# A change to a kernel

A Trainium2 kernel in raw Bass. Each change is traced through the code before it is run; then its result is given, and at the end why.

## The inputs

The reference program's inputs, by name, type and shape:

~~~text
x: float32 [16, 256, 256]
ctx_768: float32 [16, 120, 192]
mask_BxS_bf1: bool [16, 256]
mask_BxS2_bf1: bool [16, 120]
L0_xattn_Wq: float32 [256, 512]
L0_xattn_Wk: float32 [192, 512]
L0_xattn_Wv: float32 [192, 512]
L0_xattn_Wo: float32 [512, 256]
L0_xattn_bo: float32 [256]
L0_ffn_weight: float32 [256, 256]
L0_ffn_bias: float32 [256]
L1_xattn_w_q: float32 [256, 256]
L1_xattn_b_q: float32 [256]
L1_xattn_w_k: float32 [192, 256]
L1_xattn_b_k: float32 [256]
L1_xattn_w_v: float32 [192, 256]
L1_xattn_b_v: float32 [256]
L1_xattn_w_o: float32 [256, 256]
L1_xattn_b_o: float32 [256]
L1_ffn_gate_w: float32 [16, 256]
L1_ffn_expert_w: float32 [16, 256, 256]
L1_ffn_expert_b: float32 [16, 256]
L2_xattn_Wq: float32 [256, 1024]
L2_xattn_Wk: float32 [192, 1024]
L2_xattn_Wv: float32 [192, 1024]
L2_xattn_Wout: float32 [1024, 256]
L2_xattn_bout: float32 [256]
L2_ffn_ternary_weight: int32 [256, 256]
L2_ffn_bias: float32 [256]
L2_ffn_act_scale: float32 []
L3_xattn_Wq: float32 [256, 128]
L3_xattn_Wk: float32 [192, 128]
L3_xattn_Wv: float32 [192, 256]
L3_xattn_W_film_in: float32 [256, 512]
L3_xattn_b_film_in: float32 [512]
L3_xattn_W_film_out: float32 [256, 512]
L3_xattn_b_film_out: float32 [512]
L3_xattn_g_norm_in: float32 [256]
L3_xattn_b_norm_in: float32 [256]
L3_xattn_g_norm_out: float32 [256]
L3_xattn_b_norm_out: float32 [256]
L3_xattn_g_ffn: float32 [256]
L3_xattn_b_ffn: float32 [256]
L3_xattn_W1: float32 [256, 1024]
L3_xattn_b1: float32 [1024]
L3_xattn_W2: float32 [1024, 256]
L3_xattn_b2: float32 [256]
L3_xattn_log_dt: float32 [256]
L3_xattn_A_re: float32 [256, 64]
L3_xattn_A_im: float32 [256, 64]
L3_xattn_C_re: float32 [256, 64]
L3_xattn_C_im: float32 [256, 64]
L3_xattn_D_skip: float32 [256]
L3_xattn_mod_gate: float32 []
L3_ffn_Wr: float32 [8, 256]
L3_ffn_Wqkv: float32 [8, 256, 384]
L3_ffn_Wo: float32 [8, 128, 256]
~~~

## The kernel

This version passes the check below. Parts that the changes do not touch are left out, as marked.

~~~python
from contextlib import ExitStack
import numpy as np
import concourse.bass as bass
from concourse import mybir
F32 = mybir.dt.float32
BF16 = mybir.dt.bfloat16
F32R = mybir.dt.float32r
I32 = mybir.dt.int32
U32 = mybir.dt.uint32
U8 = mybir.dt.uint8
ALU = mybir.AluOpType
ACT = mybir.ActivationFunctionType
AX = mybir.AxisListType
P = 128
B, S, D = 16, 256, 256
NCTX, DC = 120, 192
# ... lines 17 to 19 left out
CP = DC // 2
# ... lines 21 to 31 left out
        self.sem, self.base = sem, 0
    def count(self, n):
        return self.base + n + 1
class Chain:
    def __init__(self, eng, sem):
        self.eng, self.sem, self.n = eng, sem, 0
# ... lines 38 to 41 left out
    def restart_always(self):
        self.eng.sem_clear(self.sem)
        self.n = 0
# ... lines 45 to 82 left out
        self.psum = ctx.enter_context(nc.psum_tensor("psum", [P, 8, 512], F32))
# ... lines 84 to 140 left out
def place_states(nc, w, ctx):
    w.held["states"] = ctx.enter_context(nc.sbuf_tensor("ssm_states", [P, len(STATE_PARTS), HALF_D], F32))
def place_powers(nc, w, ctx):
    w.held["powers"] = ctx.enter_context(nc.sbuf_tensor("powers", [P, DK, TILES * P], F32))
    w.held["spare"] = ctx.enter_context(nc.sbuf_tensor("spare", [P, SPARE], F32))
def state(w, name, upto=None):
    first = STATE_AT[name]
    if upto is None:
# ... lines 149 to 281 left out
def attention_and_int8_stage(nc, w, ctx):
# ... lines 283 to 297 left out
    ctx_t = sb("ctx_t", [CP, 2, B, NCTX])
    ctx_b = sb("ctx_b", [CP, 2, NCTX])
# ... lines 300 to 329 left out
    sig = w.counter
# ... lines 331 to 333 left out
    ctx_copied, k_psum, k_ready, v_psum, v_ready = (
        sig(n) for n in ("ctx_copied", "k_psum", "k_ready", "v_psum", "v_ready"))
    xn_ready, xn_t_psum, xn_t_ready = sig("xn_ready"), sig("xn_t_psum"), sig("xn_t_ready")
    q_psum, q_ready = sig("q_psum"), sig("q_ready")
    scores_psum, shifted, exped = sig("scores_psum"), sig("shifted"), sig("exped")
# ... lines 339 to 365 left out
    with nc.allow_non_contiguous_dma(reason="rows of a weight for each part"), nc.Block() as block:
        @block.sync
        def _(sp):
# ... lines 369 to 372 left out
            ctx_rows = io["ctx_t"].rearrange("(k p) b j -> p k b j", p=CP)
            for k in range(2):
                sp.dma_start(ctx_t[:, k, 0:FIRST_CTX, :], ctx_rows[:, k, 0:FIRST_CTX, :]).then_inc(keys_loaded.sem, 16)
# ... lines 376 to 383 left out
            for k in range(2):
                sp.dma_start(ctx_t[:, k, FIRST_CTX:B, :], ctx_rows[:, k, FIRST_CTX:B, :]).then_inc(ctx_loaded.sem, 16)
# ... lines 386 to 392 left out
        def _(pool):
            chain = Chain(pool, w.chains["pool"])
            def turn(t, s, batch, exists):
                if s == 0:
                    chain.restart_always()
                if s == 0 and exists(4):
                    if exists(2):
                        pool.wait_ge(v_psum.sem, v_psum.count(batch + 1))
                    pool.tensor_copy(ctx_b[:, :, :], ctx_t[:, :, batch + 2, :]).then_inc(ctx_copied.sem, 1)
# ... lines 402 to 426 left out
            chain.restart_always()
        @block.vector
        def _(dve):
# ... lines 430 to 450 left out
            def turn(t, s, batch, exists):
                if s == 0:
                    chain.restart_always()
# ... lines 454 to 512 left out
            chain.restart_always()
# ... lines 514 to 565 left out
        def _(pe):
# ... lines 567 to 576 left out
            def turn(t, s, batch, exists):
# ... lines 578 to 604 left out
                if s == 0 and exists(4):
                    pe.wait_ge(ctx_copied.sem, ctx_copied.count(batch + 2))
                    for m in range(parts):
                        for k in range(2):
                            last = pe.matmul(w.psum[:, k_bank, m * NCTX:(m + 1) * NCTX],
                                             wk[:, k, m * P:(m + 1) * P], ctx_b[:, k, :],
                                             start=(k == 0), stop=(k == 1))
                    last.then_inc(k_psum.sem, 1)
                if s == 1 and exists(3):
                    for k in range(2):
                        last = pe.matmul(w.psum[0:NCTX, v_bank, 0:inner], ctx_b[:, k, :], wv[:, k, :],
# ... lines 616 to 664 left out
    w.advance(**{name: B for name in ("ctx_copied", "k_psum", "k_ready", "v_psum", "v_ready")})
# ... lines 666 to 672 left out
def narrow_heads_stage(tag, q_w, k_w, v_w, o_w, o_b, q_b, k_b, v_b):
# ... lines 674 to 681 left out
    def place(nc, w, ctx):
# ... lines 683 to 690 left out
        ctx_t = sb("ctx_t", [CP, 2, B, NCTX])
        bq = sb("bq", [P, parts])
        bk = sb("bk", [P, parts])
        w.held[tag] = (wq, wk, wv, wo, bo, bv, ctx_t, bq, bk, 16 * 9)
    def issue(sp, w):
        io = w.io
        wq, wk, wv, wo, bo, bv, ctx_t, bq, bk, _ = w.held[tag]
# ... lines 698 to 706 left out
        sp.dma_start(ctx_t[:, :, :, :],
                     io["ctx_t"].rearrange("(k p) b j -> p k b j", p=CP)).then_inc(loaded.sem, 16)
    def stage(nc, w, ctx):
        def sb(name, shape, dt=F32):
            return ctx.enter_context(nc.sbuf_tensor(f"{tag}_{name}", shape, dt))
        wq, wk, wv, wo, bo, bv, ctx_t, bq, bk, all_loaded = w.held[tag]
# ... lines 713 to 718 left out
        ctx_b = sb("ctx_b", [CP, 2, NCTX])
# ... lines 720 to 732 left out
        sig = w.counter
        ctx_copied, k_psum, k_ready, v_psum, v_ready = (
            sig(n) for n in ("ctx_copied", "k_psum", "k_ready", "v_psum", "v_ready"))
        xn_ready, xn_t_psum, xn_t_ready = sig("xn_ready"), sig("xn_t_psum"), sig("xn_t_ready")
        q_psum, q_ready = sig("q_psum"), sig("q_ready")
        scores_psum, shifted, exped = sig("scores_psum"), sig("shifted"), sig("exped")
# ... lines 739 to 763 left out
        with nc.Block() as block:
# ... lines 765 to 768 left out
            def _(pool):
# ... lines 770 to 772 left out
                def turn(t, s, batch, exists):
                    if s == 0:
                        chain.restart_always()
                    if s == 1 and exists(3):
                        if exists(1):
                            pool.wait_ge(v_psum.sem, v_psum.count(batch + 1))
                        pool.tensor_copy(ctx_b[:, :, :], ctx_t[:, :, batch + 2, :]).then_inc(ctx_copied.sem, 1)
# ... lines 780 to 800 left out
                chain.restart_always()
            @block.vector
            def _(dve):
# ... lines 804 to 822 left out
                def turn(t, s, batch, exists):
                    if s == 0:
                        chain.restart_always()
# ... lines 826 to 850 left out
                chain.restart_always()
# ... lines 852 to 907 left out
            def _(pe):
# ... lines 909 to 916 left out
                def turn(t, s, batch, exists):
# ... lines 918 to 942 left out
                    if s == 1 and exists(3):
                        pe.wait_ge(ctx_copied.sem, ctx_copied.count(batch + 2))
                        if exists(1):
                            pe.wait_ge(prob_t_ready.sem, prob_t_ready.count((t + 1) * groups + 1))
                        for m in range(parts):
                            for k in range(2):
                                last = pe.matmul(kv_cols[:, m * NCTX:(m + 1) * NCTX], wk[:, k, m * P:(m + 1) * P],
                                                 ctx_b[:, k, :], start=(k == 0), stop=(k == 1))
                        last.then_inc(k_psum.sem, 1)
                    if s == 0 and exists(2):
                        if exists(1):
                            pe.wait_ge(prob_t_ready.sem, prob_t_ready.count((t + 1) * groups + 1))
                        for k in range(2):
                            last = pe.matmul(kv_cols[0:NCTX, :], ctx_b[:, k, :], wv[:, k, :], start=(k == 0),
# ... lines 957 to 1010 left out
        w.advance(**{name: B for name in ("ctx_copied", "k_psum", "k_ready", "v_psum", "v_ready")})
# ... lines 1012 to 1021 left out
def place_experts(nc, w, ctx):
    w.held["experts"] = ctx.enter_context(nc.sbuf_tensor("moe_we", [P, DK, EXPERTS, D], F32))
# ... lines 1024 to 1070 left out
def experts_stage(nc, w, ctx):
# ... lines 1072 to 1090 left out
    sig = w.counter
# ... lines 1092 to 1098 left out
    with nc.Block() as block:
        @block.gpsimd
        def _(pool):
# ... lines 1102 to 1108 left out
            with pool.Fori(0, B) as i:
                chain.restart_always()
                for s in range(LANES):
                    prepare(i * LANES + s + 1, 1 - s)
            chain.restart_always()
        @block.vector
        def _(dve):
# ... lines 1116 to 1167 left out
            chain.restart_always()
            with dve.Fori(0, B - 1) as i:
                chain.restart_always()
                for s in range(LANES):
                    tile(i * LANES + s, s, True)
            chain.restart_always()
            for s in range(LANES):
                tile(TILES - LANES + s, s, s == 0)
            chain.restart_always()
# ... lines 1177 to 1248 left out
def global_attention_stage(nc, w, ctx):
# ... lines 1250 to 1265 left out
    ctx_room = sb("ctx_t", [P, 2, KEYS])
    ctx_t = ctx_room[0:CP, :, :]
# ... lines 1268 to 1285 left out
    sig = w.counter
# ... lines 1287 to 1292 left out
    scores_psum, bias_ready, exped = sig("scores_psum"), sig("shifted"), sig("exped")
# ... lines 1294 to 1311 left out
    with nc.Block() as block:
        @block.sync
        def _(sp):
            sp.dma_start(ctx_t[:, :, :], io["ctx_t"].rearrange("(k p) b j -> p k (b j)", p=CP)
# ... lines 1316 to 1323 left out
        def _(pool):
            chain = Chain(pool, w.chains["pool"])
            chain.restart_always()
# ... lines 1327 to 1335 left out
            chain.restart_always()
        @block.vector
        def _(dve):
            chain = Chain(dve, w.chains["dve"])
            chain.restart_always()
# ... lines 1341 to 1364 left out
            chain.restart_always()
# ... lines 1366 to 1391 left out
        def _(pe):
            for i in range(B):
# ... lines 1394 to 1401 left out
                if i in KEYS_BEHIND:
# ... lines 1403 to 1406 left out
                    for k in range(2):
                        last = pe.matmul(w.psum[:, c, 0:chunk], wk[:, k, :], ctx_t[:, k, c * chunk:(c + 1) * chunk],
# ... lines 1409 to 1423 left out
    with nc.Block() as block:
# ... lines 1425 to 1441 left out
        def _(pool):
            chain = Chain(pool, w.chains["pool"])
            chain.restart_always()
# ... lines 1445 to 1454 left out
            chain.restart_always()
            far_powers(pool, w, chain, ctx_room)
            chain.restart_always()
        @block.vector
        def _(dve):
# ... lines 1460 to 1495 left out
            def head(h, first, last):
                chain.restart_always()
# ... lines 1498 to 1525 left out
            chain.restart_always()
# ... lines 1527 to 1533 left out
            chain.restart_always()
# ... lines 1535 to 1595 left out
        def _(pe):
# ... lines 1597 to 1602 left out
            def keys(h, c, free):
                if c == 0:
                    pe.wait_ge(kv_loaded.sem, kv_loaded.base + 32 * h + 32)
                if free is not None:
                    pe.wait_ge(exped.sem, exped.count(free + c))
                for k in range(2):
                    last = pe.matmul(w.psum[:, c, 0:chunk], wk[:, k, :], ctx_t[:, k, c * chunk:(c + 1) * chunk],
                                     start=(k == 0), stop=(k == 1))
                last.then_inc(k_psum.sem, 1)
            def values(h, s, bank):
                for e, a in enumerate(shares[s]):
                    for k in range(2):
                        last = pe.matmul(w.psum[:, bank, e * dim:(e + 1) * dim], ctx_t[:, k, a * P:(a + 1) * P],
# ... lines 1616 to 1622 left out
            def scores(n, par, j, new_keys=None, fresh=False):
# ... lines 1624 to 1626 left out
                for c in range(chunks):
                    if new_keys is not None and j == 0:
# ... lines 1629 to 1740 left out
def ternary_and_spectrum_stage(nc, w, ctx):
# ... lines 1742 to 1761 left out
    sig = w.counter
# ... lines 1763 to 1778 left out
    with nc.allow_non_contiguous_dma(reason="biases by partition"), nc.Block() as block:
# ... lines 1780 to 1790 left out
        def _(pool):
            chain = Chain(pool, w.chains["pool"])
            chain.restart_always()
# ... lines 1794 to 1810 left out
        def _(dve):
            chain = Chain(dve, w.chains["dve"])
            chain.restart_always()
# ... lines 1814 to 1951 left out
def place_selective(nc, w, ctx):
# ... lines 1953 to 1956 left out
    w.held["selective"] = {
# ... lines 1958 to 1964 left out
        "vision_u8": keep("vision_u8", [P, B, NCTX], U8), "ctx_t": keep("ctx_t", [CP, 2, B, NCTX])}
def issue_selective(sp, w):
# ... lines 1967 to 1970 left out
    sp.dma_start(held["ctx_t"][:, :, :, :],
                 io["ctx_t"].rearrange("(k p) b j -> p k b j", p=CP)).then_inc(loaded.sem, 16)
# ... lines 1973 to 1986 left out
def selective_stage(nc, w, ctx):
# ... lines 1988 to 1994 left out
    text_u8, vision_u8, ctx_t, g_ffn, b_ffn = (held[n] for n in ("text_u8", "vision_u8", "ctx_t", "g_ffn", "b_ffn"))
# ... lines 1996 to 2005 left out
        return flat.rearrange(f"p ({' '.join(names)}) -> p {' '.join(names)}",
                              **{c: n for c, n in zip(names[1:], shape[2:])})
    rows_high = sb("rows_high", [2, D], F32R)
    row_parts = sb("row_parts", [P, D], F32R)
    is_low = sb("is_low", [2, 1])
    ones_r = sb("ones_r", [P, P], F32R)
    text = sb("text", [P, TILES])
    vision = sb("vision", [P, B, NCTX])
    ctx_b = sb("ctx_b", [CP, 2, NCTX])
    k_t = sb("k_t", [P, NCTX])
    wv_t = sb("wv_t", [P, DK, 2, CP])
    v_film = sb("v_film", [CP, 2, 4 * D])
    ctx_film = [sb(f"ctx_film{n}", [NCTX + 1, 4 * D]) for n in range(2)]
    q_t = sb("q_t", [P, LANES, P])
    top = sb("top", [P, heads, LANES])
    best = sb("best", [P, heads, LANES, 8])
    total = sb("total", [P, heads, LANES])
    mean = sb("mean", [P, LANES, NCTX])
    mean_t = sb("mean_t", [NCTX + 1, LANES, P])
    hid = reused(0, [P, HT, LANES, P])
    film = hid.rearrange("p (n k x) l t -> p n k (x l t)", n=2, k=DK)
    u_in = [reused(0, [P, LANES, D]) for _ in range(2)]
    scale_out = [reused(0, [P, LANES, D]) for _ in range(2)]
    prod = [reused(1, [P, DK, D]) for _ in range(4)]
    spectrum = reused(1, [P, 2 * DK, D])
    shift_out = reused(1, [P, LANES, D])
    xl = [reused(2, [P, LANES, D]) for _ in range(2)]
    xt_base = [reused(2, [P, LANES, D]) for _ in range(2)]
    mods_in = reused(2, [P, LANES, 2 * D])
    score = reused(2, [P, heads, LANES, NCTX])
    rest = reused(2, [P, heads, LANES, NCTX])
    y = reused(2, [P, LANES, D])
    xt = reused(2, [P, LANES, D])
    h = reused(2, [P, LANES, D])
    h_t = reused(2, [P, DK, LANES, P])
    xl_t = reused(2, [P, DK, LANES, P])
    norms = {half: (sb(f"stats_{half}", [P, LANES, 6]), sb(f"mean_var_{half}", [P, LANES, 2]),
                    sb(f"rstd_{half}", [P, LANES]), sb(f"offset_{half}", [P, LANES])) for half in "ab"}
    rstd_of_normed = [sb(f"rstd_of_normed{n}", [P, LANES]) for n in range(2)]
    minus_one = sb("minus_one", [P, LANES])
    sig = w.counter
    loaded, late_loaded = sig("selective_loaded"), sig("late_weights_loaded")
    all_loaded = 16 * 16
    rows_ready, b1_psum, w1_ready = sig("rows_ready"), sig("b1_psum"), sig("w1_ready")
    film_loaded, v_psum, v_ready = sig("rest_loaded"), sig("v_psum"), sig("v_ready")
    all_film_loaded = film_loaded.base + 16 * 8
    once = ("ctx_copied", "kv_ready", "kv_copied", "xl_ready", "xl_t_psum", "xl_t_ready", "q_psum", "q_ready",
            "scores_half", "scores_psum", "scores_kept", "struck", "exped", "mean_ready", "mean_t_psum", "mean_t_ready",
            "stats_a", "rstd_a", "rstd_normed", "u_base", "yn_ready", "film_in_psum", "film_in_ready", "film_out_psum", "film_out_ready", "u_ready", "base_ready",
            "y_psum", "xt_made", "h_ready", "h_t_psum", "h_t_ready", "ffn_psum", "ffn_kept", "x_biased", "x_updated")
    twice = ("ctx_film_psum", "ctx_film_ready", "freq_psum", "spec_ready", "stats_b", "rstd_b")
    four_times = ("hid_psum", "hid_ready")
    def need(eng, name, n):
# ... lines 2059 to 2067 stand in the diff
        for n in range(B - 4, B + 1):
            iteration((n + 3, (n + 3) % 2) if n + 3 < B else None, (n + 2, n % 2) if n + 2 < B else None,
                      (n + 1, (n + 1) % 2) if n + 1 < B else None, (n, n % 2) if n < B else None, n - 1)
    def scale_rows(pool, chain, half, n):
        _, mean_var, r, offset = norms[half]
        need(pool, f"stats_{half}", n)
        pool.tensor_tensor(offset[:, :], mean_var[:, :, 0], minus_one[:, :], ALU.mult)
        chain.link(pool.tensor_tensor(r[:, :], mean_var[:, :, 1], w.eps[:, :], ALU.add))
        chain.link(pool.tensor_tensor(r[:, :], r[:, :], w.neg_half[:, :], ALU.pow))
        pool.tensor_tensor(offset[:, :], offset[:, :], r[:, :], ALU.mult).then_inc(sig(f"rstd_{half}").sem, 1)
    def scale_normed_rows(pool, chain, p):
        _, mean_var, r, _ = norms["a"]
        r2 = rstd_of_normed[p][:, :]
        chain.link(pool.tensor_tensor(r2, mean_var[:, :, 1], r[:, :], ALU.mult))
        chain.link(pool.tensor_tensor(r2, r2, r[:, :], ALU.mult))
        chain.link(pool.tensor_tensor(r2, r2, w.eps[:, :], ALU.add))
        pool.tensor_tensor(r2, r2, w.neg_half[:, :], ALU.pow).then_inc(sig("rstd_normed").sem, 1)
    def both_tiles(i):
        return w.x_res[:, bass.ds(i * LANES, LANES), :]
    with nc.Block() as block:
        @block.sync
        def _(sp):
            io = w.io
            for n, end in enumerate(("in", "out")):
                sp.dma_start(film[:, n, :, :], io[f"L3_xattn_W_film_{end}"].rearrange("(k p) n -> p k n", p=P)
                             ).then_inc(film_loaded.sem, 16)
                for p in range(2):
                    sp.dma_start(ctx_film[p][NCTX:NCTX + 1, FILM_AT[f"film_{end}"]],
                                 io[f"L3_xattn_b_film_{end}"].partition_broadcast(1)).then_inc(film_loaded.sem, 16)
            for s in range(LANES):
                sp.dma_start(mean_t[NCTX:NCTX + 1, s, :], io["upto"][0:1, :]).then_inc(film_loaded.sem, 16)
        @block.gpsimd
# ... lines 2100 to 2109 stand in the diff
                if done is not None:
                    scale_rows(pool, chain, "b", 2 * done + 1)
                if M:
                    i, p = M
                    need(pool, "xl_ready", i - 1)
                    scale_rows(pool, chain, "a", i)
                    need(pool, "u_base", i - 2)
                    scale_normed_rows(pool, chain, p)
                if now:
                    i, p = now
                    scale_rows(pool, chain, "b", 2 * i)
                    need(pool, "xl_ready", i)
                    pool.tensor_tensor(both_tiles(i), both_tiles(i),
                                       rows["b_norm_out"][:, :].unsqueeze(1).to_broadcast([P, LANES, D]),
                                       ALU.add).then_inc(sig("x_biased").sem, 1)
                if F:
                    i, p = F
                    need(pool, "u_base", i)
                    need(pool, "film_in_ready", i)
                    chain.link(pool.tensor_tensor(u_in[p], u_in[p], mods_in[:, :, 0:D], ALU.mult))
                    pool.tensor_tensor(u_in[p], u_in[p], mods_in[:, :, D:2 * D],
                                       ALU.add).then_inc(sig("u_ready").sem, 1)
                    need(pool, "film_out_ready", i)
                    need(pool, "xt_made", i - 2)
                    pool.tensor_tensor(xt_base[p], xl[p], shift_out, ALU.add).then_inc(sig("base_ready").sem, 1)
            over_iterations(pool, iteration)
            chain.restart_always()
        @block.vector
        def _(dve):
            chain = Chain(dve, w.chains["dve"])
            link = chain.link
# ... lines 2141 to 2147 stand in the diff
            def prepare_bias():
                dve.tensor_scalar(is_low[:, :], w.ident[0:2, 1:2], -1.0, None, ALU.mult)
                dve.tensor_copy(ones_r[:, :], w.ones[:, :])
                dve.memset(row_parts[:, :].bitcast(F32), 0.0)
                link(dve.tensor_copy(rows_high[:, :], bias_rows[:, :]))
                dve.scalar_tensor_tensor(row_parts[0:2, :], rows_high[:, :].bitcast(F32), is_low[:, :],
                                         bias_rows[:, :], ALU.mult, ALU.add).then_inc(rows_ready.sem, 1)
                skip = rows["D_skip"][:, :].unsqueeze(1).to_broadcast([P, DK, D])
                dve.tensor_tensor(by_cos[:, :, :], by_cos[:, :, :], skip, ALU.add)
                link(dve.tensor_tensor(by_last[:, :, :], by_last[:, :, :], skip, ALU.add))
            def scale_w1():
                dve.wait_ge(b1_psum.sem, b1_psum.count(0))
                dve.tensor_tensor(b1[:, :], b1[:, :], w.psum[:, 7, 0:HT], ALU.add)
                for k in range(DK):
                    ins = dve.tensor_scalar(w1[:, k, :], w1[:, k, :], g_ffn[:, k:k + 1], None, ALU.mult)
                ins.then_inc(w1_ready.sem, 1)
            def stats(half, n, x):
                st, mean_var, _, _ = norms[half]
                for s in range(LANES):
                    ins = dve.bn_stats(st[:, s, :], x(s))
                link(ins)
                for s in range(LANES):
                    ins = dve.bn_aggr(mean_var[:, s, :], st[:, s, :])
                link(ins)
                dve.engine_nop().then_inc(sig(f"stats_{half}").sem, 1)
            def x_tile(i):
                return lambda s: w.x_res[:, i * LANES + s, :]
            def choose(i):
                lanes = [(hd, s) for hd in range(heads) for s in range(LANES)]
                for turn in range(top_k // 8):
                    src = score if turn == 0 else rest
                    for hd, s in lanes:
                        ins = dve.max(best[:, hd, s, :], src[:, hd, s, :])
                    link(ins)
                    for hd, s in lanes:
                        ins = dve.match_replace(rest[:, hd, s, :], best[:, hd, s, :], src[:, hd, s, :], STRUCK)
                    link(ins)
                    if turn == 0:
                        link(dve.tensor_scalar(top[:, :, :], best[:, :, :, 0], -scale, None, ALU.mult))
                        dve.engine_nop().then_inc(sig("struck").sem, 1)
            def average(i):
                need(dve, "exped", i)
                link(dve.scalar_tensor_tensor(score, rest, STRUCK, score, ALU.is_equal, ALU.mult))
                link(dve.tensor_reduce(total[:, :, :], score, AX.X, ALU.add))
                link(dve.reciprocal(total[:, :, :], total[:, :, :]))
                link(dve.tensor_tensor(total[:, :, :], total[:, :, :],
                                       text[:, bass.ds(i * LANES, LANES)].unsqueeze(1)
                                       .to_broadcast([P, heads, LANES]), ALU.mult))
                need(dve, "mean_t_psum", i - 1)
                for s in range(LANES):
                    ins = dve.tensor_scalar(mean[:, s, :], score[:, 0, s, :], total[:, 0, s:s + 1], None, ALU.mult)
                link(ins)
                for hd in range(1, heads):
                    for s in range(LANES):
                        ins = dve.scalar_tensor_tensor(mean[:, s, :], score[:, hd, s, :], total[:, hd, s:s + 1],
                                                       mean[:, s, :], ALU.mult, ALU.add)
                    link(ins)
                dve.engine_nop().then_inc(sig("mean_ready").sem, 1)
            def iteration(M, T, F, now, done):
                chain.restart_always()
                x_cos = w.psum[:, 4, :].rearrange("p (k d) -> p k d", d=D)
                x_sin = w.psum[:, 5, :].rearrange("p (k d) -> p k d", d=D)
                if done is not None:
                    need(dve, "ffn_psum", done)
                    link(dve.tensor_tensor(xt, w.psum[:, 4:6, 0:D], xt, ALU.add))
                    dve.engine_nop().then_inc(sig("ffn_kept").sem, 1)
                    stats("b", 2 * done + 1, lambda s: xt[:, s, :])
                if M:
# ... lines 2216 to 2221 stand in the diff
                    need(dve, "y_psum", i - 1)
                    dve.tensor_tensor(prod[0], x_cos, by_cos[:, :, :], ALU.mult)
                    dve.tensor_tensor(prod[2], x_cos, by_sin[:, :, :], ALU.mult)
                    need(dve, "freq_psum", 2 * i + 1)
                    link(dve.tensor_tensor(prod[1], x_sin, by_sin[:, :, :], ALU.mult))
                    dve.tensor_tensor(spectrum[:, 0:DK, :], prod[0], prod[1],
                                      ALU.subtract).then_inc(sig("spec_ready").sem, 1)
                    link(dve.tensor_tensor(prod[3], x_sin, by_last[:, :, :], ALU.mult))
                    dve.tensor_tensor(spectrum[:, DK:2 * DK, :], prod[2], prod[3],
                                      ALU.add).then_inc(sig("spec_ready").sem, 1)
                if T:
                    i, p = T
                    need(dve, "freq_psum", 2 * (i - 2) + 1)
                    need(dve, "xl_ready", i)
                    need(dve, "rstd_normed", i)
                    for s in range(LANES):
                        ins = dve.scalar_tensor_tensor(u_in[p][:, s, :], xl[p][:, s, :], rstd_of_normed[p][:, s:s + 1],
                                                       rows["g_norm_in"][:, :], ALU.mult, ALU.mult)
# ... lines 2240 to 2245 stand in the diff
                                           ALU.mult))
                    need(dve, "x_biased", done)
                    dve.tensor_tensor(both_tiles(done), both_tiles(done), y, ALU.add).then_inc(sig("x_updated").sem, 1)
                if now:
                    i, p = now
                    need(dve, "film_out_ready", i)
                    need(dve, "y_psum", i)
                    link(dve.tensor_tensor(xt, w.psum[:, 6:8, 0:D], scale_out[p], ALU.mult))
                    need(dve, "base_ready", i)
                    link(dve.tensor_tensor(xt, xt, xt_base[p], ALU.add))
                    dve.engine_nop().then_inc(sig("xt_made").sem, 1)
                    stats("b", 2 * i, lambda s: xt[:, s, :])
                if T:
                    i, p = T
                    need(dve, "scores_psum", i)
                    places = [P, 2, heads, NCTX]
                    link(dve.tensor_tensor(score.rearrange("p (k h) l j -> p k (h l) j", k=2),
                                           w.psum[:, 0:2, 0:4 * NCTX].rearrange("p k (x j) -> p k x j", j=NCTX),
                                           vision[:, i, :].unsqueeze(1).unsqueeze(1).to_broadcast(places), ALU.add))
# ... lines 2265 to 2275 stand in the diff
        def _(act):
            act.wait_ge(loaded.sem, all_loaded)
            def keep_v_film():
                act.wait_ge(v_psum.sem, v_psum.count(0))
                act.activation(wv_t[:, :, :, :], w.psum[:, 6, 0:DK * 2 * CP]
                               .rearrange("p (c k m) -> p c k m", c=DK, m=CP), ACT.Copy).then_inc(v_ready.sem, 1)
                for n in range(2):
                    for k in range(2):
                        act.wait_ge(v_psum.sem, v_psum.count(1 + 2 * n + k))
                        act.activation(v_film[:, k, n * 2 * D:(n + 1) * 2 * D], w.psum[0:CP, 4 + 2 * n + k, :],
                                       ACT.Copy).then_inc(v_ready.sem, 1)
            def keep_ctx_film(i, p, n):
                need(act, "ctx_film_psum", 2 * i + n)
                act.activation(ctx_film[p][0:NCTX, n * 2 * D:(n + 1) * 2 * D], w.psum[0:NCTX, 4 + n, :],
                               ACT.Copy).then_inc(sig("ctx_film_ready").sem, 1)
            def normalise(half, x, to):
                _, _, r, offset = norms[half]
                for s in range(LANES):
                    ins = act.activation(to[:, s, :], x(s), ACT.Identity, scale=r[:, s:s + 1], bias=offset[:, s:s + 1])
                return ins
            def iteration(M, T, F, now, done):
                if T:
                    i, p = T
                    need(act, "rstd_a", i)
                    need(act, "base_ready", i - 2)
                    normalise("a", lambda s: w.x_res[:, i * LANES + s, :], xl[p]).then_inc(sig("xl_ready").sem, 1)
                    need(act, "kv_ready", i)
                    act.activation(k_t[:, :], w.psum[:, 0, 0:NCTX], ACT.Copy).then_inc(sig("kv_copied").sem, 1)
                if F:
                    i, p = F
                    need(act, "mean_t_psum", i)
                    act.activation(mean_t[0:NCTX, :, :], w.psum[0:NCTX, 1, 0:LANES * P].rearrange(
                        "p (l t) -> p l t", t=P), ACT.Copy).then_inc(sig("mean_t_ready").sem, 1)
                if done is not None:
                    need(act, "rstd_b", 2 * done + 1)
                    normalise("b", lambda s: xt[:, s, :], y).then_inc(sig("yn_ready").sem, 1)
                if T:
                    i, p = T
                    need(act, "xl_t_psum", i)
                    act.activation(xl_t, w.psum[:, 1, :].rearrange("p (k l t) -> p k l t", k=DK, t=P),
                                   ACT.Copy).then_inc(sig("xl_t_ready").sem, 1)
                if T:
                    i, p = T
                    need(act, "q_psum", i)
                    act.activation(q_t[:, :, :], w.psum[:, 1, 0:LANES * P].rearrange("p (l t) -> p l t", t=P),
                                   ACT.Copy).then_inc(sig("q_ready").sem, 1)
                if T and isinstance(T[0], int) and T[0] == 0:
                    keep_v_film()
                if F:
                    i, p = F
                    need(act, "film_in_psum", i)
                    need(act, "u_ready", i - 1)
# ... lines 2328 to 2352 left out
                if now:
                    i, p = now
                    for c in range(4):
                        need(act, "hid_psum", i * 4 + c)
                        for m in range(2):
                            j = 2 * c + m
                            ins = act.activation(hid[:, j, :, :], w.psum[:, 4 + c, m * D:(m + 1) * D]
                                                 .rearrange("p (l t) -> p l t", t=P),
                                                 ACT.Gelu, bias=b1[:, j:j + 1])
                        ins.then_inc(sig("hid_ready").sem, 1)
                if F:
                    i, p = F
                    need(act, "film_out_psum", i)
                    need(act, "xt_made", i - 2)
                    act.activation(scale_out[p], w.psum[:, 2:4, 0:D], ACT.Identity, scale=gate[:, 0:1],
                                   bias=w.ones[:, 0:1])
                    need(act, "base_ready", i - 1)
                    act.activation(shift_out, w.psum[:, 2:4, D:2 * D], ACT.Copy,
                                   scale=gate[:, 0:1]).then_inc(sig("film_out_ready").sem, 1)
            over_iterations(act, iteration)
        @block.tensor
        def _(pe):
            pe.wait_ge(loaded.sem, all_loaded)
            def shift_b1():
                pe.wait_ge(late_loaded.sem, 16 * 4)
                for j in range(HT):
                    for k in range(DK):
                        last = pe.matmul(w.psum[:, 7, j:j + 1], w1[:, k, j * P:(j + 1) * P], b_ffn[:, k:k + 1],
                                         start=(k == 0), stop=(k == DK - 1))
                last.then_inc(b1_psum.sem, 1)
            def films(i, p, name):
                for s in range(LANES):
                    last = pe.matmul(w.psum[:, 2 + s, :], mean_t[:, s, :], ctx_film[p][:, FILM_AT[name]],
                                     start=True, stop=True)
                last.then_inc(sig(f"{name}_psum").sem, 1)
            def values_by_film():
                pe.wait_ge(film_loaded.sem, all_film_loaded)
                for c in range(DK):
                    for k in range(2):
                        at = (c * 2 + k) * CP
                        last = pe.transpose(w.psum[:, 6, at:at + CP], wv[:, k, c * P:(c + 1) * P], w.ident[0:CP, 0:CP])
                last.then_inc(v_psum.sem, 1)
                pe.wait_ge(v_ready.sem, v_ready.count(0))
                for n in range(2):
                    for k in range(2):
                        for c in range(DK):
                            last = pe.matmul(w.psum[0:CP, 4 + 2 * n + k, :], wv_t[:, c, k, :], film[:, n, c, :],
                                             start=(c == 0), stop=(c == DK - 1))
                        last.then_inc(v_psum.sem, 1)
                pe.wait_ge(v_ready.sem, v_ready.count(4))
            def ctx_by_film(i, n):
                for k in range(2):
                    last = pe.matmul(w.psum[0:NCTX, 4 + n, :], ctx_b[:, k, :], v_film[:, k, n * 2 * D:(n + 1) * 2 * D],
# ... lines 2406 to 2413 stand in the diff
                    need(pe, "ctx_copied", i)
                    for k in range(2):
                        last = pe.matmul(w.psum[:, 0, 0:NCTX], wk[:, k, :], ctx_b[:, k, :], start=(k == 0), stop=(k == 1))
                    last.then_inc(sig("kv_ready").sem, 1)
# ... lines 2418 to 2423 stand in the diff
                if now:
# ... lines 2425 to 2432 stand in the diff
                                             forward[:, s, f * P:(f + 1) * P], u_in[p][:, s, :],
                                             start=(s == 0), stop=(s == LANES - 1))
                        if f % 2 == 1:
                            last.then_inc(sig("freq_psum").sem, 1)
                if F:
                    need(pe, "mean_t_ready", F[0])
                if T:
                    i, p = T
                    need(pe, "kv_copied", i)
                    need(pe, "xl_ready", i)
                    for k in range(DK):
                        for s in range(LANES):
                            at = (k * LANES + s) * P
                            last = pe.transpose(w.psum[:, 1, at:at + P], xl[p][:, s, k * P:(k + 1) * P],
                                                w.ident[:, :])
                    last.then_inc(sig("xl_t_psum").sem, 1)
                if T:
                    i, p = T
                    need(pe, "xl_t_ready", i)
                    for k in range(DK):
                        last = pe.matmul(w.psum[:, 1, 0:LANES * P], wq[:, k, :], xl_t[:, k, :, :],
                                         start=(k == 0), stop=(k == DK - 1))
# ... lines 2455 to 2460 stand in the diff
                        for s in range(LANES):
                            last = pe.matmul(w.psum[:, 6 + s, 0:D], backward[:, f, s, :],
                                             spectrum[:, f, :], start=(f == 0), stop=(f == 3))
                    last.then_inc(sig("y_psum").sem, 1)
                if T:
                    i, p = T
                    need(pe, "q_ready", i)
                    for odd in range(2):
                        if odd:
                            need(pe, "scores_half", i)
                        for s in range(LANES):
                            for hd in (odd, 2 + odd):
                                part = slice(hd * dim, (hd + 1) * dim)
                                at = (odd * LANES + s) * NCTX
                                last = pe.matmul(w.psum[:, hd // 2, at:at + NCTX], q_t[part, s, :], k_t[part, :],
                                                 start=True, stop=True)
# ... lines 2477 to 2482 stand in the diff
                    need(pe, "ctx_film_ready", 2 * i + 1)
                    films(i, p, "film_in")
                if T and isinstance(T[0], int) and T[0] == 0:
                    values_by_film()
                if T:
                    ctx_by_film(T[0], 0)
                if now:
                    i, p = now
                    need(pe, "h_ready", i)
                    for k in range(DK):
                        for s in range(LANES):
                            at = (k * LANES + s) * P
                            last = pe.transpose(w.psum[:, 7, at:at + P], h[:, s, k * P:(k + 1) * P], w.ident[:, :])
                    last.then_inc(sig("h_t_psum").sem, 1)
                if T:
                    ctx_by_film(T[0], 1)
                if now:
                    i, p = now
                    need(pe, "h_t_ready", i)
                    for c in range(4):
                        if T and c < 2:
                            need(pe, "ctx_film_ready", 2 * T[0] + c)
                        for m in range(2):
                            j = 2 * c + m
                            for k in range(DK):
                                last = pe.matmul(w.psum[:, 4 + c, m * D:(m + 1) * D],
                                                 w1[:, k, j * P:(j + 1) * P], h_t[:, k, :, :],
                                                 start=(k == 0), stop=(k == DK - 1))
                        last.then_inc(sig("hid_psum").sem, 1)
                if F:
                    i, p = F
                    need(pe, "film_in_ready", i)
                    films(i, p, "film_out")
                if now:
                    i, p = now
                    need(pe, "hid_ready", i * 4 + 1)
                    if isinstance(i, int) and i == 0:
                        pe.wait_ge(rows_ready.sem, rows_ready.count(0))
                    for s in range(LANES):
                        pe.matmul(w.psum[:, 4 + s, 0:D], ones_r[:, :], row_parts[:, :], start=True, stop=False)
                    for j in range(HT):
                        if j % 2 == 0 and j >= 4:
                            need(pe, "hid_ready", i * 4 + j // 2)
                        for s in range(LANES):
                            last = pe.matmul(w.psum[:, 4 + s, 0:D], hid[:, j, s, :], w2[:, j, :],
                                             start=False, stop=(j == HT - 1))
                    last.then_inc(sig("ffn_psum").sem, 1)
            over_iterations(pe, iteration)
    w.advance(**{name: B for name in once})
    w.advance(**{name: 2 * B for name in twice})
    w.advance(**{name: 4 * B for name in four_times})
    w.advance(rows_ready=1, b1_psum=1, w1_ready=1, v_psum=5, v_ready=5)
    film_loaded.base = all_film_loaded
def chosen_attention_stage(nc, w, ctx):
# ... lines 2537 to 2579 left out
    sig = w.counter
# ... lines 2581 to 2589 left out
    def need(eng, name, n):
        if n >= 0:
            eng.wait_ge(sig(name).sem, sig(name).count(n))
# ... lines 2593 to 2598 left out
    with nc.Block() as block:
# ... lines 2600 to 2619 left out
        def _(pool):
            chain = Chain(pool, w.chains["pool"])
            chain.restart_always()
# ... lines 2623 to 2638 left out
            chain.restart_always()
        @block.vector
        def _(dve):
            chain = Chain(dve, w.chains["dve"])
            chain.restart_always()
# ... lines 2644 to 2745 left out
            chain.restart_always()
# ... lines 2747 to 2824 left out
                last.then_inc(sig("scores_psum").sem, 1)
# ... lines 2826 to 2973 left out
def lay_out(inputs):
# ... lines 2975 to 2982 left out
    arrays["ctx_t"] = np.ascontiguousarray(np.transpose(array("ctx_768"), (2, 0, 1)))
# ... lines 2984 to 3010 left out
~~~

## The check

Each version is built for the chip and then run in the instruction-level simulator with its race detector on. The run must end, and the outputs must be finite and agree with the reference within bounds. A version can fail by a data race, a semaphore race, a deadlock, NaN or inf, wrong values, a read of memory that it has not written, or a refusal by the build. The simulator fills memory that was never written with NaN and refuses most reads of bytes that still belong to an earlier tile. The race detector takes semaphore waits and drains, with what follows from them, as order. Queue order serves between TensorE's matmuls and transposes, except in the row-tile case below; on another engine it does not order a compute instruction's write after an earlier compute instruction's read, whatever the distance. It also counts as data races, when nothing orders them, two engines on one PSUM bank and 32-partition quadrant, reads included; two matmuls from different row tiles of one tiling mode into one bank and quadrant; and two Pool instructions in which different Q7 cores both read or both write the same 16 partitions, the cores being counted from each operand's start partition. A wait on an engine's compute instruction covers its earlier compute instructions. Most reads of SBUF or PSUM bytes last written under another tensor's name are refused, padding included.

## Change 1, to the kernel above

~~~diff
--- before.py
+++ after.py
@@ -2059,9 +2059,13 @@
         if not (isinstance(n, int) and n < 0):
             eng.wait_ge(sig(name).sem, sig(name).count(n))
     def over_iterations(eng, iteration):
-        for n in range(-3, 2):
-            iteration((n + 3, (n + 3) % 2), (n + 2, n % 2) if n >= -2 else None, (n + 1, (n + 1) % 2) if n >= -1 else None,
-                      (n, n % 2) if n >= 0 else None, n - 1 if n >= 1 else None)
+        iteration((0, 0), None, None, None, None)
+        iteration((1, 1), (0, 0), None, None, None)
+        iteration((2, 0), (1, 1), None, None, None)
+        iteration(None, None, (0, 0), None, None)
+        iteration((3, 1), (2, 0), None, (0, 0), None)
+        iteration(None, None, (1, 1), None, None)
+        iteration((4, 0), (3, 1), (2, 0), (1, 1), 0)
         with eng.Fori(1, B // 2 - 2) as t:
             iteration((2 * t + 3, 1), (2 * t + 2, 0), (2 * t + 1, 1), (2 * t, 0), 2 * t - 1)
             iteration((2 * t + 4, 0), (2 * t + 3, 1), (2 * t + 2, 0), (2 * t + 1, 1), 2 * t)
@@ -2100,10 +2104,11 @@
         def _(pool):
             chain = Chain(pool, w.chains["pool"])
             pool.wait_ge(loaded.sem, all_loaded)
+            pool.tensor_copy(ctx_b[:, :, :], ctx_t[:, :, 0, :]).then_inc(sig("ctx_copied").sem, 1)
             chain.link(pool.memset(minus_one[:, :], -1.0))
             def iteration(M, T, F, now, done):
                 chain.restart_always()
-                if T:
+                if T and not (isinstance(T[0], int) and T[0] == 0):
                     i, p = T
                     need(pool, "ctx_film_psum", 2 * i - 1)
                     pool.tensor_copy(ctx_b[:, :, :], ctx_t[:, :, i, :]).then_inc(sig("ctx_copied").sem, 1)
@@ -2141,7 +2146,6 @@
             def prepare_rows():
                 dve.wait_ge(loaded.sem, all_loaded)
                 dve.tensor_copy(text[:, :], text_u8[:, :])
-                chain.restart_always()
                 link(dve.tensor_scalar(vision[:, :, :], vision_u8[:, :, :], -1.0, 3.0e38, ALU.add, ALU.mult))
                 link(dve.tensor_scalar(vision[:, :, :], vision[:, :, :], 3.0e38, None, ALU.mult))
                 link(dve.tensor_scalar(text[:, :], text[:, :], 1.0 / heads, None, ALU.mult))
@@ -2216,6 +2220,8 @@
                     i, p = M
                     need(dve, "rstd_normed", i - 1)
                     stats("a", i, x_tile(i))
+                    if isinstance(i, int) and i == 0:
+                        prepare_rows()
                 if now:
                     i, p = now
                     need(dve, "freq_psum", 2 * i)
@@ -2240,6 +2246,8 @@
                     link(ins)
                     dve.tensor_tensor(u_in[p], u_in[p], rows["b_norm_in"][:, :].unsqueeze(1).to_broadcast([P, LANES, D]),
                                       ALU.add).then_inc(sig("u_base").sem, 1)
+                    if isinstance(i, int) and i == 0:
+                        prepare_bias()
                 if done is not None:
                     need(dve, "yn_ready", done)
                     link(dve.tensor_tensor(y, y, rows["g_norm_out"][:, :].unsqueeze(1).to_broadcast([P, LANES, D]),
@@ -2265,11 +2273,8 @@
                     dve.engine_nop().then_inc(sig("scores_kept").sem, 1)
                     choose(i)
                     average(i)
-                if T and isinstance(T[0], int) and T[0] == 0:
-                    prepare_bias()
                 if T and isinstance(T[0], int) and T[0] == 1:
                     scale_w1()
-            prepare_rows()
             over_iterations(dve, iteration)
             chain.restart_always()
         @block.scalar
@@ -2406,8 +2411,6 @@
                                      start=(k == 0), stop=(k == 1))
                 last.then_inc(sig("ctx_film_psum").sem, 1)
             def iteration(M, T, F, now, done):
-                if T and isinstance(T[0], int) and T[0] == 1:
-                    shift_b1()
                 if T:
                     i, p = T
                     need(pe, "scores_kept", i - 1)
@@ -2418,6 +2421,8 @@
                 if F:
                     i, p = F
                     need(pe, "mean_ready", i)
+                    if T is None and isinstance(i, int) and i < 2:
+                        need(pe, "scores_kept", i + 1)
                     for s in range(LANES):
                         last = pe.transpose(w.psum[0:NCTX, 1, s * P:(s + 1) * P], mean[:, s, :], w.ident[:, :])
                     last.then_inc(sig("mean_t_psum").sem, 1)
@@ -2425,8 +2430,6 @@
                     i, p = now
                     need(pe, "u_ready", i)
                     need(pe, "ffn_kept", i - 1)
-                    if isinstance(i, int) and i == 0:
-                        pe.wait_ge(w1_ready.sem, w1_ready.count(0))
                     for f in range(4):
                         for s in range(LANES):
                             last = pe.matmul(w.psum[:, 4 + f // 2, (f % 2) * D:(f % 2 + 1) * D],
@@ -2455,6 +2458,8 @@
                     last.then_inc(sig("q_psum").sem, 1)
                 if now:
                     i, p = now
+                    if isinstance(i, int) and i == 0:
+                        pe.wait_ge(w1_ready.sem, w1_ready.count(0))
                     for f in range(4):
                         if f % 2 == 0:
                             need(pe, "spec_ready", 2 * i + f // 2)
@@ -2477,6 +2482,8 @@
                         if not odd:
                             last.then_inc(sig("scores_half").sem, 1)
                     last.then_inc(sig("scores_psum").sem, 1)
+                if T and isinstance(T[0], int) and T[0] == 1:
+                    shift_b1()
                 if F:
                     i, p = F
                     need(pe, "film_out_ready", i - 1)
~~~

### Trace

1. Hunks in order.
 - `over_iterations`: the lead-in becomes seven calls, I0 to I6. I0 M0; I1 M1,T0; I2 M2,T1; I3 F0; I4 M3,T2,now0; I5 F1; I6 M4,T3,F2,now1,done0.
 - Pool: the copy of `ctx_t[..0..]` to `ctx_b` moves to the front; the T copy skips i=0.
 - `prepare_rows`: loses one `restart_always` and moves from before the loop into M0.
 - `prepare_bias`: moves from the end of T0 to just after `u_base`.
 - PE `shift_b1` (bank 7): moves from the start of T1 to after T1's scores.
 - PE F transposes (bank 1): gain `scores_kept(i+1)` for F without T where i < 2.
 - PE `w1_ready` wait: moves from before freq (banks 4, 5) to before y (banks 6, 7).

2. Coverage. M is 0,1,2,3,4, T 0..3, F 0..2, now 0,1, done 0, with parities equal to i mod 2. `Fori` at t=1 starts with M5,T4,F3,now2,done1. At t=5 its second call is M14,T13,F12,now11,done10, and the tail at n=12 gives M15,T14,F13,now12,done11. No tile is skipped or doubled, so the `advance` totals hold.

3. Pool copy. `ctx_b` is written after `loaded`, under its own name. `ctx_copied` rises once there and not in T0, since `T[0] == 0` is skipped; T1 raises it to 2 after `ctx_film_psum(1)`, which PE makes in I1. PE's `need(pe, "ctx_copied", 0)` sees the right copy. In `Fori` the index is not an int, so the copy stays. The count agrees.

4. `prepare_rows` in M0. Is text read too soon without the restart? `tensor_copy(text)` is followed by two linked vision operations before `text * 1/heads`; each link counts on the chain semaphore and, by its use, holds the following instruction (its body is left out). A wait on a later DVE instruction covers the copy. DVE's stats(0) before `loaded` reads only `x_res`. The first reads of `vision`, `text` and `rows` outside `prepare_rows` come in T0, after the `loaded` wait inside `prepare_rows`. The iteration's own restart precedes it. Closed.

5. `prepare_bias` after `u_base`. It reads `bias_rows`, `w.ident` and `rows`, and changes `by_cos` and `by_last`, whose first reader is now0 in I4. `loaded` was waited on by DVE in I0. Where each weight is loaded is left out; no printed line ties these to `late_loaded`, for which DVE had no wait at the old place either. `is_low` and the `row_parts` memset are covered by the link on `rows_high`; the two last operations end in a link. `rows_ready` is met by PE at now0. No wait on another engine stands inside the block.

6. Averages against F. DVE I2: `average(1)` needs `mean_t_psum(0)`, now made in PE I3, which first needs `scores_kept(1)`. Is that a cycle? `scores_kept` is raised before `choose(i)` and `average(i)`, so PE I3 gets both `mean_ready(0)` and `scores_kept(1)` and transposes. PE's rest of I2 needs scores, `late_loaded` and ctx films, nothing after `average(1)`. DVE then runs `scale_w1`, on `b1_psum` from I2. No cycle.

7. The same for `average(2)` in I4, which needs `mean_t_psum(1)` from PE I5. PE must finish now0 first: `spec_ready` comes from DVE earlier in I4, `w1_ready` from DVE I2, and `xt_made` and stats_b(0) precede T2's scores on DVE. The printed DVE body has no h or h_t step, so those lie in the unseen ScalarE lines 2328 to 2352. `hid_ready` is ScalarE's. ScalarE's exp for T2 can depend on `struck`, which precedes `average`. PE reaches I5, finds `mean_ready(1)` and `scores_kept(2)`, and frees DVE. Closed.

8. Pool and ScalarE waits. I3 F0: `u_base(0)`, `film_in_ready(0)`, `film_out_ready(0)`, giving `base_ready(0)`. I4 ScalarE T2 needs `base_ready(0)`: done. Pool M3 needs `xl_ready(2)` and `u_base(1)`: both available. I5 F1: ScalarE needs `base_ready(0)`, giving `base_ready(1)`. I6: T3 needs `base_ready(1)`; F2 needs `xt_made(0)`, from DVE I4; done0 needs `ffn_psum(0)`, from PE I4. stats_b goes 0 in I4, then 1, 2 in I6, on DVE and Pool alike. A middle trip, t=3, has M9,T8,F7,now6,done5, the relations of the unchanged loop.

9. Bank 1. I3's transposes overwrite scores(1): DVE's read is closed by the new `scores_kept(1)`; I5's by `scores_kept(2)`. The Trainium skill's PSUM page makes any two engines on one bank and quadrant at once an error, so ScalarE's read of mean_t must also end before T2's transposes there: PE waits `mean_t_ready(F[0])` inside I3 and I5 themselves. I6 has T3, whose `scores_kept(2)` wait comes first. The scores' row tiles, too, are finished before those transposes, by the same wait.

10. Banks 4 and 5. In I2 there is no F, so the old wait `ctx_film_ready(1)` no longer stands before `ctx_by_film(1, 0)`. Can ScalarE still be reading ctx film 0? PE in I2 waits `kv_copied(1)` and `q_ready(1)`, which ScalarE issues in I2, after its I1 work. The call of `keep_ctx_film` is left out, but PE's `need(pe, "ctx_film_ready", 2 * T[0] + c)` before hid requires it in the same iteration as T. A wait on a later ScalarE instruction covers the earlier ones, and ScalarE's queue is strict FIFO by that PSUM page. Closed. In I4, freq(0) writes banks 4 and 5 after `mean_t_ready(0)`, an I3 instruction that covers ScalarE's I2 copies. In I6, freq(1) waits `ffn_kept(0)`; I5 touches only banks 1, 2 and 3.

11. Banks 6 and 7. `shift_b1` follows `v_ready(4)`, so ScalarE's reads of bank 7 are over. DVE reads bank 7 in `scale_w1`; until `w1_ready`, PE writes banks 1 to 5 and 0 only. The y matmuls wait on `w1_ready`. `w1` and `b1` are first used by hid and Gelu after that.

12. Buffers. `ctx_film[0]` is rewritten for T2 in I4 after both films of F0 in I3; `ctx_film[1]` for T3 in I6 after F1 in I5. `u_in[0]` for T2 waits `freq_psum(1)`, `u_in[1]` for T3 waits `freq_psum(3)`. `mean` is rewritten only after `mean_t_psum(i-1)`. `hid` shares `film`'s place but is written at now0, long after `values_by_film`. No new tensor is allocated, so the space total stands still.

13. Weighing. No fault appears on the printed lines. The riskiest access is `ctx_by_film(1, 0)` into bank 4 in I2 without F's wait; `need(pe, "kv_copied", i)` closes it. The remaining uncertainty is the ScalarE lines left out. The forecast is a pass.

Verdict before the run: it passes the check (chance of passing: 85 in 100).

### Result

The version passed the check. It also gave the right result on a Trainium2 chip.

## Why change 1 passed

A near version failed with a data race:

~~~text
PsumBankConflict: PSUM bank conflict (core 0): PE WRITE(psum) and the earlier DVE READ(psum) both use PSUM bank 1, partitions 0-31, and nothing orders them: the earlier instruction is DVE instruction #5252 and engine PE is only synchronized with DVE instructions through #5243.
Prior Instruction I-15968 : DVE TensorTensor wait:S[scores_psum]>=1123 out=[dt.float32@spare_set+3072:[[7680, 128], [1, 960]]] in=[dt.float32@psum_set:[[4096, 128], [512, 2], [1, 480]], dt.float32@sel_vision_set+120:[[1920, 128], [0, 2], [0, 4], [1, 120]]] op=AluOpType.add  update:S[dve_chain]++1
[cut]
~~~

From that version to this one:

~~~diff
--- before.py
+++ after.py
@@ -2422,4 +2422,6 @@
                     i, p = F
                     need(pe, "mean_ready", i)
+                    if T is None and isinstance(i, int) and i < 2:
+                        need(pe, "scores_kept", i + 1)
                     for s in range(LANES):
                         last = pe.transpose(w.psum[0:NCTX, 1, s * P:(s + 1) * P], mean[:, s, :], w.ident[:, :])
~~~

The weak place is the lead-in call `iteration(None, None, (0, 0), None, None)`, an F with no T. With a T, PE first runs `need(pe, "scores_kept", i - 1)` ahead of F's transposes into `w.psum[0:NCTX, 1, ...]`. Without one, only `need(pe, "mean_ready", i)` stands there, and `mean_ready(0)` comes from `average(0)`, before DVE's score read for T1. That read is `w.psum[:, 0:2, 0:4 * NCTX]`, which includes bank 1.

The near version lacks only the added wait, and its message names this pair: a PE write and an earlier DVE `TensorTensor` on bank 1. The `sel_vision_set+120` operand is `vision[:, i, :]` with i = 1, since NCTX is 120. PE is synchronized only through #5243, likely the `mean_ready(0)` increment, while the read is #5252.

Here `need(pe, "scores_kept", i + 1)` asks for `scores_kept(1)`, raised by an `engine_nop` after the linked read. It is raised before `choose` and `average`, so DVE's own wait on `mean_t_psum(0)` in `average(1)` makes no cycle. The second such call, for F1, waits on `scores_kept(2)`.

The deciding rule, two engines on one bank and quadrant with nothing ordering them, comes from the message; the PSUM skill page makes two engines there at once a hardware error. The near version on a chip: not run.

The trace in hindsight. The forecast was right. Step 9 decided it: it names DVE's read of scores(1) and closes it with the added wait, the pair in the near version's message. Step 6 shows rightly that this wait makes no cycle, because `scores_kept` precedes `average`. Step 13 ranks `ctx_by_film(1, 0)` into bank 4 as riskiest, whereas the near run failed on bank 1; its closing line holds given step 10.

Steps 4 (body of `link`), 5 (where weights load), 7 (ScalarE's h steps) and 10 and 12 (the call of `keep_ctx_film`) rested on left-out lines. The pass settles those doubts for the simulator's check, and the chip gave the right result.

To carry over. When a pipeline's lead-in is split so that one stage runs without another, check which waits the absent stage performed for a PSUM bank they share, and that the replacement waits on the latest reader of that bank, from an increment raised before the reading engine can block.
